# A change to a kernel

A Trainium2 kernel in raw Bass. Each change is traced through the code before it is run; then its result is given, and at the end why.

## The inputs

From the reference program:

~~~python
kernel_name = 'mk_xattn_ffn_d2_seqx_r4_c2a5bc'
~~~

The reference program's inputs, by name, type and shape:

~~~text
x: float32 [2, 1024, 256]
ctx_768: float32 [2, 77, 192]
mask_BxS2_bk0: bool [2, 77]
L0_xattn_ln_x_g: float32 [192]
L0_xattn_ln_x_b: float32 [192]
L0_xattn_ln_l_g: float32 [256]
L0_xattn_ln_l_b: float32 [256]
L0_xattn_qn_g: float32 [64]
L0_xattn_kn_g: float32 [64]
L0_xattn_Wq: float32 [256, 256]
L0_xattn_Wkv: float32 [512, 192]
L0_xattn_Wlkv: float32 [512, 256]
L0_xattn_Wo: float32 [256, 256]
L0_xattn_bo: float32 [256]
L0_ffn_W1: float32 [1024, 256]
L0_ffn_b1: float32 [1024]
L0_ffn_W2: float32 [256, 1024]
L0_ffn_b2: float32 [256]
L0_ffn_scale: float32 []
L1_xattn_Wq: float32 [256, 512]
L1_xattn_Wk: float32 [192, 512]
L1_xattn_Wv: float32 [192, 512]
L1_xattn_Wo: float32 [512, 256]
L1_xattn_bo: float32 [256]
L1_ffn_router_w: float32 [8, 256]
L1_ffn_w1: float32 [8, 256, 1024]
L1_ffn_b1: float32 [8, 1024]
L1_ffn_w2: float32 [8, 1024, 256]
L1_ffn_b2: float32 [8, 256]
~~~

## The kernel

This version passes the check below. Parts that the changes do not touch are left out, as marked.

~~~python
from contextlib import ExitStack
import concourse.bass as bass
from concourse import mybir
F32 = mybir.dt.float32
F32R = mybir.dt.float32r
BF16 = mybir.dt.bfloat16
I32 = mybir.dt.int32
U32 = mybir.dt.uint32
U8 = mybir.dt.uint8
ALU = mybir.AluOpType
ACT = mybir.ActivationFunctionType
AX = mybir.AxisListType
B, S, D, DC, SC = 2, 1024, 256, 192, 77
NT = B * S // 128
H0, DH = 4, 64
# ... lines 16 to 21 left out
SIZE = {F32: 4, F32R: 4, I32: 4, U32: 4, BF16: 2, U8: 1}
HEADS = [(b, h) for b in range(B) for h in range(H0)]
COLS = [(0, 128), (128, 128), (256, 128), (384, 128), (512, 2)]
HALVES = [(0, 256), (256, 258)]
GATHERED = ((0, (0, 1)), (1, (2, 3, 4)))
# ... lines 27 to 35 stand in the diff
    owed = [0.0] * len(sides)
    for _ in main:
        for i, (side, per) in enumerate(sides):
            owed[i] += per
            while owed[i] >= 1.0:
                owed[i] -= 1.0
                next(side, None)
def rows_sent(hi, hf):
    return hi // 2 + (hi % 2 == 1 or hf == 1)
def both(*streams):
    for s_ in streams:
        yield from s_
def spaced(*streams):
    for s_ in streams:
        yield from s_
        yield
def drain(*streams):
    for s_ in both(*streams):
        pass
def idle(n):
    for _ in range(n):
        yield
def last_routes(p2, n4, p3, p4):
    drain(n4)
    for stream in (p2, p2, p3, p4, p3, p3, p4, p4, p2, p3, p3, p4, p4):
        next(stream, None)
    drain(p2, p3, p4)
def build(nc, A, out, y_dram):
    with ExitStack() as root:
# ... lines 65 to 67 left out
        bank = [ps[:, i, :] for i in range(8)]
        base = (nc.sbuf_base + 63) // 64 * 64
        class Arena:
            def __init__(self, at):
                self.at = at
            def __call__(self, name, shape, dt=F32):
                n = 1
                for d in shape[1:]:
                    n *= d
                size = (n * SIZE[dt] + 31) // 32 * 32
                t = nc.alloc_sbuf_tensor_at(name, shape, dt, offset=self.at)
                self.at += size
                assert self.at <= nc.sbuf_usable_end, (name, self.at)
                return t
# ... lines 82 to 101 left out
        RP = Arena(R0.at)
        wqk = [RP(f"wqk{i}", [128, 2, 512], F32R)[:, :, :] for i in range(2)]
        wv = [RP(f"wv{i}", [128, 2, 256], F32R)[:, :, :] for i in range(2)]
        wc = RP("wc", [128, 2, 512])
        ctx0 = RP("ctx0", [SC, B, DC])
        lxg = RP("lxg", [128, 2])
        lxb = RP("lxb", [128, 2])
        ctxT = RP("ctxT", [128, 2, SC + 1])
        qkr = RP("qkr", [128, 4, 256])
        qkn = RP("qkn", [128, 8, 2, 2, DH])
        kcn = RP("kcn", [SC, H0 + 1, DH])
        sq = RP("sq", [128, 2, 512])
        csq = RP("csq", [SC, 256])
        ssq = RP("ssq", [128, 3, 32])
# ... lines 116 to 122 stand in the diff
        QA = RA("QA", [128, H0, S], F32R)
# ... lines 124 to 130 stand in the diff
        mcol = RA("mcol", [SC, B])
# ... lines 132 to 142 stand in the diff
                  Arena(ot_at + 4160)("wqk_in1", [128, 2, 256])[:, :, :]]
        s2 = Arena(R0.at)
        w1 = s2("w1", [128, 2, FF])
        lrow = s2("lrow", [128, 16, D], F32R)
# ... lines 147 to 159 stand in the diff
        wqT = s3("wqT", [128, 4, D])
        wkv = s3("wkv", [128, 2, 2, 512])
        wo1 = s3("wo1", [128, 4, D])
        cT = s3("cT", [128, 2, B, 80])
        KD = s3("KD", [128, B, 4, 2 * SC])
# ... lines 165 to 168 left out
        assert s3.at <= qa_at
        s3 = Arena(qa_at)
        VW = [s3(f"VW{i}", [128, B, 5, D], F32R) for i in range(2)]
        VD = s3("VD", [128, 4 * 770])
        assert s3.at - 4 * (3080 - 2464) <= qa_at + 32768
# ... lines 174 to 178 left out
        assert s3.at <= wr_at
        sc_at = wr_at - 15 * 1024
        assert s3.at <= sc_at
        sC = Arena(sc_at)
# ... lines 183 to 255 left out
        g_init = sem("g_init")
# ... lines 257 to 261 left out
        g_wlo = sem("g_wlo")
# ... lines 263 to 284 left out
        p_pv = sem("p_pv")
# ... lines 286 to 314 left out
        v_init = sem("v_init")
# ... lines 316 to 320 left out
        v_ot = sem("v_ot")
# ... lines 322 to 351 left out
        a_vc = sem("a_vc")
        a_sq = sem("a_sq")
        a_raw = sem("a_raw")
        a_v = sem("a_v")
# ... lines 356 to 360 left out
        a_exp = sem("a_exp")
# ... lines 362 to 375 left out
        a_wh = sem("a_wh")
        a_yT = sem("a_yT")
        NORM = {k: i + 1 for i, k in enumerate(
            [("ln", 0), ("ln", 1), ("ctx", 0), ("ln", 2), ("ln", 3), ("ctx", 1)] + [("lnf", g) for g in range(4)]
# ... lines 380 to 388 stand in the diff
                    busy[b] = None
            def warm(m, n):
                clear(m)
                for _ in range(n):
                    pe.transpose(bank[m][:, 0:128], ident[:, :], ident[:, :])
            def three(o, pairs):
                calls = [(l[1], r[0]) for l, r in pairs] + [(l[0], r[1]) for l, r in pairs] + [(l[0], r[0]) for l, r in pairs]
                for n, (l, r) in enumerate(calls):
                    op = pe.matmul(o, l, r, start=n == 0, stop=n == len(calls) - 1)
                return op
            def transposed(src, call, pick, done):
                for k in range(2):
                    b = pick(k)
                    clear(b)
# ... lines 403 to 405 left out
                    busy[b] = done(k)
                    yield
            def ln(b, pick):
                for g in (2 * b, 2 * b + 1):
                    yield from idle(5)
# ... lines 411 to 440 left out
            def project(b, p, j, m):
# ... lines 442 to 445 left out
                if b == 0 and j == 0:
                    pe.wait_ge(a_whi, 3 * p + 1)
                    pe.wait_ge(g_wlo, 3 * p + 1)
                two_tiles(b, j, m, wqk[0][:, :, w], wqk[1][:, :, w]).then_inc(p_qk, 1)
            def values(b, j, m):
                clear(m)
                if b == 0 and j == 0:
                    pe.wait_ge(a_whi, 2)
                    pe.wait_ge(g_wlo, 2)
# ... lines 455 to 478 left out
            def head(b, h, pick):
                H = 4 * b + h
                for gi in range(2):
                    m = at_bank["head", H, gi] = pick(2 * gi)
                    clear(m)
                    if H == 1:
                        pe.wait_ge(v_init, 2)
# ... lines 486 to 513 left out
            def max_row(hi, hf):
                clear(0)
                pe.wait_ge(v_mr, 2 * hi + hf + 1)
                pe.transpose(ps[0:4, 0, 0:128], mx[:, hi % 2, 4 * hf:4 * hf + 4], ident[:, :]).then_inc(p_mT, 1)
                busy[0] = (a_mrt, 2 * hi + hf + 1)
            def wo_tile(hi, qt):
                h, m = hi % H0, 2 if hi < 7 else LAST_WO[qt]
                c = slice(128 * qt, 128 * qt + 128)
                clear(m)
                if qt % 4 == 0:
                    pe.wait_ge(v_ot, 2 * hi + qt // 4 + 1)
                if hi == 0 and qt == 0:
                    pe.wait_ge(a_whi, 3)
                    pe.wait_ge(g_wlo, 3)
                three(bank[m][:, 0:258], [((OT[0][:, c], OT[1][:, c]), (wo[0][:, h, :], wo[1][:, h, :]))]).then_inc(p_wo, 1)
                busy[m] = (v_x, 8 * hi + qt + 1)
            def attention(hi):
                b, h = HEADS[hi]
                units = [(hf, kt) for hf in range(2) for kt in range(9)]
                def pv(u):
                    hf, kt = units[u]
                    K = 128 if kt < 8 else SC
                    if kt == 0:
                        clear(6 + hf)
                    pe.wait_ge(a_exp, 18 * hi + u + 1)
                    if hf == 0 and kt == 0 and h == 0:
                        pe.wait_ge(a_v, 4 * b + 4)
                        pe.wait_ge(a_vc, 2 * b + 2)
                    pe.matmul(bank[6 + hf][0:65, :], VA[b][0:K, kt, h, :], PT[u % 4][0:K, :], start=kt == 0,
# ... lines 543 to 552 stand in the diff
                    clear(m)
                    if u == 0:
                        pe.wait_ge(v_ka, 2 * hi + 2)
                        pe.wait_ge(a_kb, 2 * hi + 2)
                        pe.wait_ge(a_kc, hi + 1)
                    if kt == 0 and hi + hf == 0:
                        pe.wait_ge(a_mrt, 1)
                    elif kt == 0:
# ... lines 561 to 569 stand in the diff
                        max_row(0, 1)
                    when = MAX_AT if hi == 0 else range(0, 16, 2)
                    if hi < 7 and u in when:
                        max_tile(hi + 1, when.index(u))
                    if hi < 7 and u == (11 if hi == 0 else 9):
                        max_row(hi + 1, 0)
                    if hi < 7 and u == 17:
                        max_row(hi + 1, 1)
# ... lines 578 to 584 stand in the diff
                pe.wait_ge(v_z, 4 + g + 1)
                yield from transposed(yb[g % 2], 4 + g, pick, lambda k: (v_xt, 2 * (4 + g) + k + 1))
            def w1_lora(b, pick):
                for n in range(4):
                    k, a = divmod(n, 2)
                    m = pick(n)
                    clear(m)
# ... lines 592 to 598 left out
                    busy[m] = (v_we, 4 * b + n + 1)
                    yield
            def w2_lora(b, pairs):
                for k in range(2):
                    for m in pairs[k]:
                        clear(m)
# ... lines 605 to 730 left out
            def product(n):
                b, T, m = n // 8, PT1[n % 2], 1 + n % 2
                K = [128, 128, 128, 128, 104]
# ... lines 734 to 737 left out
                three(bank[m][:, 0:256], [((T[0][0:K[c], c, :], T[1][0:K[c], c, :]),
                                           (VW[0][0:K[c], b, c, :], VW[1][0:K[c], b, c, :])) for c in range(5)]).then_inc(p_pv, 1)
# ... lines 740 to 1039 left out
        def vector_program(v):
            made = {"st": 0, "unit": 0}
# ... lines 1042 to 1074 left out
            def halves_x(g, k, src):
# ... lines 1076 to 1079 left out
                v.tensor_tensor(lo, src[:, :], f(hi), ALU.subtract).then_inc(v_xt, 1)
# ... lines 1081 to 1096 left out
            def ctx_centred(b):
                v.wait_ge(g_rstd, NORM["ctx", b])
                v.wait_ge(p_xt, 6 if b else 2)
                v.tensor_scalar(yb[0][0:SC, 0, 0:DC], ctx0[:, b, :], mv[0:SC, 4 * b, 0:1], rs[0:SC, 4 * b:4 * b + 1],
                                ALU.subtract, ALU.mult).then_inc(v_cz, 1)
            def ctx_squares(b):
                v.wait_ge(a_vc, 2 * b + 1)
# ... lines 1104 to 1106 left out
            def ctx_keys(b, m):
                v.wait_ge(g_rc, 3 * b + 1)
                v.wait_ge(a_vc, 2 * b + 2 if b else 1)
                if b:
                    v.wait_ge(p_kc, 4)
                v.tensor_tensor(kcn[:, 0:H0, :], bank[m][0:SC, 0:256].rearrange("p (h d) -> p h d", h=H0),
                                ssc[:, 2, :].unsqueeze(2).to_broadcast([SC, H0, DH]), ALU.mult).then_inc(v_kcn, 1)
# ... lines 1114 to 1148 left out
            def second_squares(i):
                v.wait_ge(a_raw, 5)
                mean_square(4 * i, 4, 1, sq[:, i, :].rearrange("p (t j d) -> p t j d", t=4, j=2)).then_inc(v_mc, 1)
            def second_normalised():
# ... lines 1153 to 1158 left out
                op.then_inc(v_init, 1)
                yield
            def proj(b, p):
                P = 2 * b + p
                for j in range(4):
# ... lines 1164 to 1166 left out
                    if j % 2:
                        v.wait_ge(g_rq, 4 * P + j + 1)
                        if j == 1:
                            v.wait_ge(p_ht, 4 * P)
                        normalised(2 * j - 2, 4, qkr[:, :, :].rearrange("p t n -> p (t n)")).then_inc(v_qkn, 1)
                        yield
            def low_q(H, gi):
                h, c = H % H0, slice(512 * gi, 512 * gi + 512)
                v.wait_ge(a_qa, 2 * H + gi + 1)
                v.tensor_tensor(QB[0:64, h, c], bank[at_bank["head", H, gi]][64:128, :], f(QA[64:128, h, c]),
                                ALU.subtract).then_inc(v_qb, 1)
# ... lines 1178 to 1180 left out
                return v.scalar_tensor_tensor(KA[64:128, h, c], bank[at_bank["head", H, gi]][0:64, :], gg[0:64, 2:3],
                                              f(KA[0:64, h, c]), ALU.mult, ALU.subtract)
            def first_key(H):
                v.wait_ge(a_ka, 2 * H + 1)
                step(v.tensor_copy(kfirst[:, :], bank[at_bank["head", H, 0]][0:64, 0:1]))
            def ctx_kept(H):
# ... lines 1187 to 1189 left out
                v.copy_predicated(kc[0:64, 0:80], mrow[0:64, H // H0, :], kfirst[:, 0:1].to_broadcast([64, 80])).then_inc(v_kx, 1)
# ... lines 1191 to 1195 left out
            def head(b, h):
# ... lines 1197 to 1225 left out
            def wo_tile(hi, qt):
                b, m = hi // H0, 2 if hi < 7 else LAST_WO[qt]
# ... lines 1228 to 1230 left out
                xs = x[:, 8 * b + qt, :]
                v.scalar_tensor_tensor(xs, bank[m][:, 0:256], rec[:, qt:qt + 1], xs, ALU.mult, ALU.add).then_inc(v_x, 1)
            def attention(hi):
                def ot(hi, hf):
                    qc = slice(512 * hf, 512 * hf + 512)
# ... lines 1236 to 1250 stand in the diff
                    yield
                if hi == 7:
# ... lines 1253 to 1259 stand in the diff
                v.wait_ge(g_rstd, NORM["lnf", g])
                if g == 0:
                    v.wait_ge(p_cT, 2)
                else:
                    v.wait_ge(p_xt, (0, 8, 10, 12)[g])
# ... lines 1265 to 1269 left out
                if g % 2 == 0:
# ... lines 1271 to 1274 left out
                    v.tensor_tensor(yl, yb[0][0:17, 0, :], f(yh), ALU.subtract).then_inc(v_lr, 1)
# ... lines 1276 to 1280 left out
            def lnf(g, pick):
                yield from lnf_norm(g)
                yield from lnf_low(g, pick)
            def lower(call, k, half_, m):
                hi, lo = (xt[j][:, k, 512 * half_:512 * half_ + 512] for j in range(2))
                v.wait_ge(a_xt, 2 * (call - 4) + k + 1)
                v.tensor_tensor(lo, bank[m], f(hi), ALU.subtract).then_inc(v_xt, 1)
# ... lines 1288 to 1302 left out
            def w2_lora(b, pairs):
                for k in range(2):
                    yield
                    j = pairs[k][0]
                    for r in range(4):
                        kt = 2 * r + k
# ... lines 1309 to 1326 left out
            def ffn1(g):
                H = hT[g % 2]
                for m in range(8):
                    if m == 0 and g >= 2:
                        v.wait_ge(p_y, 4 * (g - 1))
                    if m % 4 == 1:
                        v.wait_ge(a_g, 8 * g + m + 1)
                        v.tensor_copy(H[0][:, m, :], htmp[m % 3][:, :]).then_inc(v_hh, 1)
                    if m % 2 == 0:
                        v.wait_ge(a_hT, 6 * g + (1, 0, 2, 3, 4, 0, 5, 6)[m])
                        v.tensor_tensor(H[1][:, m, :], htmp[m % 3][:, :], f(H[0][:, m, :]), ALU.subtract).then_inc(v_hT, 1)
# ... lines 1338 to 1353 left out
            def keys_values(pick):
# ... lines 1355 to 1362 left out
                for n in range(8):
# ... lines 1364 to 1366 left out
                    v.tensor_tensor(WK[1][:, b, k, c], bank[pick(n)][:, 0:308], f(WK[0][:, b, k, c]), ALU.subtract).then_inc(v_wk, 1)
                    yield
            def values_out(banks):
# ... lines 1370 to 1372 left out
                for b in range(B):
# ... lines 1374 to 1379 left out
                    for j, c0 in enumerate((0, 2, 4)):
                        n, M = min(c0 + 2, 5) - c0, 128 if c0 < 4 else 104
                        v.wait_ge(a_vw, 3 * b + j + 1)
                        v.tensor_tensor(VW[1][0:M, b, c0:c0 + n, :],
                                        bank[banks[(1 + j) % 2]][0:M, 0:256 * n].rearrange("p (c n) -> p c n", c=n),
                                        f(VW[0][0:M, b, c0:c0 + n, :]), ALU.subtract).then_inc(v_vw, 1)
# ... lines 1386 to 1401 left out
            def scores(n):
# ... lines 1403 to 1409 left out
                v.tensor_tensor(Pb[n % 3][:, 0:616].rearrange("p (u h s) -> p u h s", u=2, h=4), pin,
                                sv.unsqueeze(3).to_broadcast([128, 2, 4, SC]), ALU.subtract).then_inc(v_sub, 1)
            def normed(n):
                v.wait_ge(a_exp, 144 + n + 1)
# ... lines 1414 to 1546 left out
            sd, wl, ln_ = last_wo(), both(idle(4), w2_lora(0, ((3, 4), (0, 1)))), both(idle(6), lnf_norm(2))
# ... lines 1548 to 1567 left out
            drain(sd, cs_)
            for g in range(1, 3):
# ... lines 1570 to 1572 left out
                drain(qs, rs_)
# ... lines 1574 to 1628 left out
            v.tensor_scalar(posf, posf, 1.0, None, ALU.subtract).then_inc(v_sel, 1)
# ... lines 1630 to 1666 left out
            def gathered(ex):
                gT = GT[ex % 2]
                for n in range(4):
# ... lines 1670 to 1673 left out
                    v.tensor_tensor(gT[1][:, k, cs], bank[2 + k][:, 0:w_], f(gT[0][:, k, cs]), ALU.subtract).then_inc(v_gT, 1)
# ... lines 1675 to 1690 left out
            drain(index(0), gathered(0))
# ... lines 1692 to 1694 left out
            for ex in range(NE):
                side_ = both(gathered(ex + 1) if ex + 1 < NE else idle(0), index(ex + 2) if ex + 2 < NE else idle(0))
                for m in range(8):
# ... lines 1698 to 1703 left out
                    v.tensor_tensor(he[1][:, m, :], het[m % 2][:, :], f(he[0][:, m, :]), ALU.subtract).then_inc(v_he, 1)
                    next(second, None)
                for n_ in range(4):
                    next(side_, None)
                    next(side_, None)
                    if n_ == 0 and ex + 1 < NE:
                        v.wait_ge(a_wh, 2 + 6 * ex + 1)
                        v.tensor_tensor(wh1[1][:, 0:1024], wr[0][:, 0:1024], f(wh1[0][:, 0:1024]), ALU.subtract).then_inc(v_wh, 1)
# ... lines 1712 to 1716 left out
                drain(side_)
                if ex + 1 < NE:
                    w2n, c = wh2[(ex + 1) % 2], slice(1024, 2048)
                    v.wait_ge(a_wh, 2 + 6 * ex + 6)
                    v.tensor_tensor(w2n[1][:, c], wr[1][:, c], f(w2n[0][:, c]), ALU.subtract).then_inc(v_wh, 1)
                row_out(ex, 1)
# ... lines 1723 to 1729 stand in the diff
                for g in (2 * b, 2 * b + 1):
                    yield from idle(5)
                    for k in range(2):
                        a.wait_ge(p_xt, 2 * g + k + 1)
                        if g:
                            a.wait_ge(v_xt, 2 * (g - 1) + k + 1)
                        a.activation(tsp[k][:, :], bank[pick(k)], ACT.Identity, bias=lnb[:, k:k + 1],
                                     scale=lng[:, k:k + 1]).then_inc(a_tsp, 1)
                        yield
            def affine(g, k, m, dst):
                a.wait_ge(p_xt, 2 * g + k + 1)
                a.activation(dst[:, :], bank[m], ACT.Identity, bias=lnb[:, k:k + 1], scale=lng[:, k:k + 1]).then_inc(a_tsp, 1)
            def ctx_turned(b, m):
# ... lines 1743 to 1745 left out
                a.activation(ctxT[:, 0, 0:SC], bank[m][:, 0:SC], ACT.Identity, bias=lxb[:, 0:1], scale=lxg[:, 0:1])
                a.activation(ctxT[0:64, 1, 0:SC], bank[m][0:64, 128:128 + SC], ACT.Identity, bias=lxb[0:64, 1:2],
                             scale=lxg[0:64, 1:2]).then_inc(a_cT, 1)
            def ctx_squares(b, m):
# ... lines 1750 to 1752 left out
                a.activation(csq[:, :], bank[m][0:SC, 0:256], ACT.Square).then_inc(a_vc, 1)
            def ctx_values(b, m):
                a.wait_ge(p_kv, 2 * b + 2)
                copy(VA[b][0:SC, 8, :, 0:64], bank[m][0:SC, 256:512].rearrange("p (h d) -> p h d", h=H0)).then_inc(a_vc, 1)
# ... lines 1757 to 1764 left out
            def values(b, j, m):
                a.wait_ge(p_v, 4 * b + j + 1)
                copy(VA[b][:, 2 * j:2 * j + 2, :, 0:64],
                     bank[m].rearrange("p (t h d) -> p t h d", t=2, h=H0)).then_inc(a_v, 1)
# ... lines 1769 to 1773 left out
            def proj(b, p):
                P = 2 * b + p
                for j in range(4):
# ... lines 1777 to 1779 left out
                    if P == 1 and j == 0:
                        a.wait_ge(v_init, 2)
                    if j % 2 == 0:
                        a.wait_ge(v_qkn, 2 * P + j // 2)
# ... lines 1784 to 1796 left out
            def high_k(H, gi):
                a.wait_ge(p_ht, 2 * H + gi + 1)
                copy(KA[0:64, H % H0, 512 * gi:512 * gi + 512], bank[at_bank["head", H, gi]][0:64, :], gg[0:64, 2:3]).then_inc(a_ka, 1)
            def again_k(H, gi):
                h, c = H % H0, slice(512 * gi, 512 * gi + 512)
                a.wait_ge(a_ka, 2 * H + gi + 1)
                copy(KB[0:64, h, c], f(KA[0:64, h, c])).then_inc(a_kb, 1)
            def high_ctx(H):
# ... lines 1805 to 1807 left out
                copy(KB[0:64, h, 1024:1104], kc[0:64, 0:80], gg[0:64, 2:3]).then_inc(a_kc, 1)
            def head(b, h):
                H = 4 * b + h
                if b:
                    a.wait_ge(p_pv, 18 * (h + 1))
# ... lines 1813 to 1829 left out
            def max_row(hi, hf):
                i = hi % 2
                a.wait_ge(p_mT, 2 * hi + hf + 1)
                if hi >= 2 and rows_sent(hi - 2, hf):
                    a.wait_ge(d_mrow[2 * i + hf], 16 * rows_sent(hi - 2, hf))
# ... lines 1835 to 1840 stand in the diff
                    if hi:
                        a.wait_ge(p_wo, 8 * (hi - 1) + 4 * hf + 4)
                    elif hf == 0:
# ... lines 1844 to 1863 stand in the diff
                        max_row(hi + 1, 0)
                    if hi < 7 and u == 17:
                        max_row(hi + 1, 1)
                    yield
                if hi == 7:
                    ot(hi, 1)
                made["unit"] = 0
            def upper(call, k, half_, m):
                a.wait_ge(p_xt, 2 * call + k + 1)
                copy(xt[0][:, k, 512 * half_:512 * half_ + 512], bank[m]).then_inc(a_xt, 1)
            def lnf(g, pick):
                yield from idle(5)
                if g == 0:
                    a.wait_ge(p_qk, 16)
                if g == 2:
                    a.wait_ge(p_h, 16)
                for k in range(2):
                    upper(4 + g, k, g % 2, pick(k))
                    yield
            def w1_lora(b):
                for n in range(4):
# ... lines 1885 to 1888 left out
                    copy(w1e[0][:, k, c], tsp[1 - n % 2][:, :]).then_inc(a_we, 1)
                    yield
            def w2_lora(b):
                for k in range(2):
                    yield
                    for r in (1, 3):
                        kt = 2 * r + k
# ... lines 1896 to 1898 left out
                        copy(w2e[0][:, kt - 2:kt + 1:2, :], tsp[r // 2][:, :].rearrange("p (r n) -> p r n", r=2)).then_inc(a_w2e, 1)
                        yield
            def ffn1(g, banks):
                H = hT[g % 2]
                for m in range(8):
# ... lines 1904 to 1909 left out
                    a.activation(htmp[m % 3][:, :], bank[banks[m % len(banks)]], ACT.Gelu, bias=b1c[:, m:m + 1]).then_inc(a_g, 1)
                    if m == 0 and g >= 2:
                        a.wait_ge(p_y, 4 * (g - 1))
                    if m % 4 != 1:
                        a.wait_ge(a_g, 8 * g + m + 1)
                        copy(H[0][:, m, :], htmp[m % 3][:, :]).then_inc(a_hT, 1)
                    yield
            def keys_values(pick):
                yield from idle(6)
                a.wait_ge(g_hT, 16)
                for n in range(8):
                    b, k, c = n // 4, n // 2 % 2, slice(308 * (n % 2), 308 * (n % 2) + 308)
                    a.wait_ge(p_wk, n + 1)
                    copy(WK[0][:, b, k, c], bank[pick(n)][:, 0:308]).then_inc(a_wk, 1)
# ... lines 1924 to 1952 left out
            def exps(n):
                a.wait_ge(v_sub, n + 1)
                a.activation(Pb[n % 3][:, 0:616], Pb[n % 3][:, 0:616], ACT.Exp, scale=DH ** -0.5).then_inc(a_exp, 1)
            def attention1(g):
# ... lines 1957 to 1962 left out
                for t in range(4):
# ... lines 1964 to 1966 left out
                    if n >= 2:
                        a.wait_ge(p_pv, 144 + n - 1)
                    copy(PT1[n % 2][0][:, :, :], src).then_inc(a_pT, 1)
# ... lines 1970 to 1989 left out
            def route_pick(r, turn, rb):
                t0, n = ROUTE[r]
                if r < 3:
                    for k in range(2):
# ... lines 1994 to 1996 left out
                        copy(xf[:, k, :], bank[turn[k % len(turn)]]).then_inc(a_xf, 1)
# ... lines 1998 to 2007 left out
                a.activation(ls, ls, ACT.Exp).then_inc(a_el, 1)
                yield
                if r >= 2:
                    c = 128 * (t0 - 8)
                    a.wait_ge(p_repT, r - 1)
                    copy(scT[:, c:c + 128 * n], bank[rb][:, 0:128 * n]).then_inc(a_scT, 1)
                yield
            def halved(dst, src, landed):
                a.wait_ge(*landed)
                copy(dst, src).then_inc(a_whi, 1)
# ... lines 2018 to 2023 left out
            def second_squares():
                a.wait_ge(a_raw, 4)
                a.wait_ge(v_ms, 4)
                a.activation(sq[:, :, :].rearrange("p a n -> p (a n)"), qkr[:, :, :].rearrange("p a n -> p (a n)"),
                             ACT.Square).then_inc(a_raw, 1)
# ... lines 2029 to 2040 left out
            a.wait_ge(v_init, 1)
# ... lines 2042 to 2060 left out
            copy(QB[64:65, 0, 0:512], bank[0][64:65, :], -1.0).then_inc(a_mrt, 1)
# ... lines 2062 to 2066 left out
            for hi in range(8):
                merge(attention(hi), (beside[hi], SIDE_RATE[hi]))
                drain(beside[hi])
# ... lines 2070 to 2073 left out
            drain(sd)
            drain(lnf(2, two), w1_lora(1), lnf(3, two))
# ... lines 2076 to 2078 left out
            drain(sd)
# ... lines 2080 to 2084 left out
            drain(sd, vw_)
            sd, ns_ = queries(1, q_), norm_n(2)
            merge(attention1(0), (sd, 0.6), (ns_, 0.8))
            drain(sd, ns_)
            for g in range(1, 3):
# ... lines 2090 to 2093 left out
                drain(qs, ns_, rs_)
# ... lines 2095 to 2097 left out
            def gathered(ex):
                for n in range(4):
# ... lines 2100 to 2104 left out
                    copy(GT[ex % 2][0][:, k, c0:c0 + w_], bank[2 + k][:, 0:w_]).then_inc(a_gT, 1)
# ... lines 2106 to 2108 left out
            for j, w_ in enumerate((wh1, wh2[0])):
                a.wait_ge(d_we[j], 16)
                copy(w_[0][:, :], wr[j][:, :]).then_inc(a_wh, 1)
            drain(gathered(0))
            for ex in range(NE):
                side_ = gathered(ex + 1) if ex + 1 < NE else idle(0)
                for m in range(8):
# ... lines 2116 to 2122 left out
                    a.activation(het[m % 2][:, :], flat[:, at_:at_ + 514], ACT.Gelu, bias=b1e[:, ex, m:m + 1]).then_inc(a_g, 1)
                    if m % 4 != 3:
# ... lines 2125 to 2127 left out
                        copy(he[0][:, m, :], het[m % 2][:, :]).then_inc(a_he, 1)
                for s in range(4):
                    next(side_, None)
                    next(side_, None)
                    if ex + 1 < NE and s < 3:
# ... lines 2133 to 2140 left out
                        for i in range(2):
                            if s == 0:
                                c = slice(1024 * i, 1024 * i + 1024)
                                copy(wh1[0][:, c], wr[0][:, c]).then_inc(a_wh, 1)
                            else:
                                c = slice(1024 * (s - 1) + 512 * i, 1024 * (s - 1) + 512 * i + 512)
                                copy(w2n[:, c], wr[1][:, c]).then_inc(a_wh, 1)
                    if s < 2:
# ... lines 2149 to 2151 left out
                        a.activation(yT[:, s, :], bank[s][:, 0:258], ACT.Identity, bias=b2e[:, ex, s:s + 1]).then_inc(a_yT, 1)
                    next(side_, None)
                    next(side_, None)
                drain(side_)
        def gpsimd_program(g_):
            made = {"st": 0}
# ... lines 2158 to 2160 left out
            def settle():
                g_.wait_ge(g_st, made["st"])
            def factors(k, n0, n, P=128):
                g_.wait_ge(v_var, NORM[k])
                g_.tensor_tensor(rs[0:P, n0:n0 + n], rs[0:P, n0:n0 + n], half[0:P, 0:n], ALU.pow).then_inc(g_rstd, 1)
# ... lines 2166 to 2168 left out
            def proj(P):
                for j in range(4):
                    c = slice(8 * j, 8 * j + 8)
                    g_.wait_ge(v_ms, 4 * P + j + 1)
# ... lines 2173 to 2177 left out
            def low(dst, src, high, n):
                g_.wait_ge(a_whi, n)
                g_.tensor_tensor(dst, src, f(high), ALU.subtract).then_inc(g_wlo, 1)
            def root_c(b):
                g_.wait_ge(v_mc, 3 * b + 1)
                g_.tensor_tensor(ssc[:, 2, :], ssc[:, 1, :], half[0:SC, 0:4], ALU.pow).then_inc(g_rc, 1)
# ... lines 2184 to 2189 stand in the diff
                add_row(g)
            def w1_lora(b):
                for n in range(4):
                    k, c = n // 2, slice(512 * (n % 2), 512 * (n % 2) + 512)
                    g_.wait_ge(a_we, 4 * b + n + 1)
                    g_.tensor_tensor(w1e[1][:, k, c], tsp[1 - n % 2][:, :], f(w1e[0][:, k, c]), ALU.subtract).then_inc(g_w1e, 1)
            def w2_lora(b):
                for k in range(2):
                    yield
                    for r in (1, 3):
                        w_ = slice(2 * r + k - 2, 2 * r + k + 1, 2)
                        g_.wait_ge(a_w2e, 4 * b + 2 * k + r // 2 + 1)
                        g_.tensor_tensor(w2e[1][:, w_, :], tsp[r // 2][:, :].rearrange("p (r n) -> p r n", r=2), f(w2e[0][:, w_, :]),
                                         ALU.subtract).then_inc(g_w2e, 1)
                        yield
            def ffn1(g):
                H = hT[g % 2]
                for m in range(8):
                    if m % 2:
# ... lines 2209 to 2212 left out
                        g_.tensor_tensor(H[1][:, m, :], htmp[m % 3][:, :], f(H[0][:, m, :]), ALU.subtract).then_inc(g_hT, 1)
# ... lines 2214 to 2295 left out
            g_.memset(ident[:, :], 0.0).then_inc(g_init, 1)
            g_.wait_ge(g_init, 1)
            g_.affine_select(out=ident[:, :], in_=ident[:, :], compare_op=ALU.not_equal, fill=1.0, base=0, pattern=[[-1, 128]],
                             channel_multiplier=1).then_inc(g_init, 1)
            g_.memset(half[:, :], -0.5).then_inc(g_init, 1)
            g_.wait_ge(g_init, 3)
            g_.memset(f(KB[64:65, :, :]), 1.0).then_inc(g_init, 1)
            g_.wait_ge(g_init, 4)
            for va in VA:
                g_.memset(va[:, :, :, 64:65], 1.0).then_inc(g_init, 1)
            g_.wait_ge(g_init, 3)
            factors(("ln", 0), 0, 4)
            factors(("ln", 1), 4, 4)
            low(wqk[1][:, :, 0:256], wqk_in[0], wqk[0][:, :, 0:256], 1)
            factors(("ctx", 0), 0, 1, SC)
# ... lines 2311 to 2313 left out
            step(g_.memset(wo_in[64:65, 1:H0, 0:256], 0.0))
# ... lines 2315 to 2325 left out
            low(wqk[1][:, :, 256:512], wqk_in[1], wqk[0][:, :, 256:512], 4)
            proj(1)
            for g in (2, 3):
                factors(("ln", g), 4 * g, 4)
            factors(("ctx", 1), 4, 1, SC)
# ... lines 2331 to 2336 stand in the diff
            g_.wait_ge(v_kcn, 2)
# ... lines 2338 to 2345 stand in the diff
                factors(("lnf", 2), 8, 4)
                yield
            sd, ln_ = both(idle(4), w2_lora(0)), third()
            merge(ffn1(0), (sd, 1.0), (ln_, 1.0))
            merge(ffn1(1), (sd, 1.0), (ln_, 1.0))
            drain(sd)
            lnf(2)
            w1_lora(1)
            lnf(3)
# ... lines 2355 to 2357 left out
            drain(sd)
# ... lines 2359 to 2370 left out
            drain(norm_n(2))
# ... lines 2372 to 2374 left out
            drain(norm_n(3))
            cs_ = constants()
            merge(attention1(0), (cs_, 0.5))
            drain(cs_)
            for g in range(1, 3):
                rs_ = both(idle(6 if g == 1 else 3), route_norm(g - 1), idle(3 if g == 1 else 6), route_pick(g - 1))
                merge(attention1(g), (rs_, 1.0))
                drain(rs_)
# ... lines 2383 to 2412 left out
            for ex in range(NE):
                if ex + 1 < NE:
                    c = slice(1024, 2048)
                    g_.wait_ge(a_wh, 2 + 6 * ex + 2)
                    g_.tensor_tensor(wh1[1][:, c], wr[0][:, c], f(wh1[0][:, c]), ALU.subtract).then_inc(g_wh, 1)
# ... lines 2418 to 2421 left out
                if ex + 1 < NE:
                    w2n = wh2[(ex + 1) % 2]
                    for i in range(2):
                        c = slice(512 * i, 512 * i + 512)
                        g_.wait_ge(a_wh, 2 + 6 * ex + 2 + i + 1)
                        g_.tensor_tensor(w2n[1][:, c], wr[1][:, c], f(w2n[0][:, c]), ALU.subtract).then_inc(g_wh, 1)
# ... lines 2428 to 2435 left out
        def sync_program(sp):
            def load_x(g):
                sp.dma_start(x[:, 4 * g:4 * g + 4, :], A["x"][4 * g:4 * g + 4].rearrange("t p d -> p t d")).then_inc(d_x[g], 16)
            def max_row(hi, hf):
                i, h, c = hi % 2, hi % H0, slice(512 * hf, 512 * hf + 512)
                sp.wait_ge(a_mrt, 2 * hi + hf + 1)
                if hi >= H0 and hf == 0:
                    sp.wait_ge(p_pv, 18 * (h + 1))
                sp.dma_start(f(QB[64:65, h, c].rearrange("p (a q) -> p a q", a=4)), f(mrt[i][hf][:, :])).then_inc(d_mrow[2 * i + hf], 16)
# ... lines 2445 to 2498 left out
            sp.wait_ge(p_pv, 144)
            sp.wait_ge(v_ot, 16)
# ... lines 2501 to 2553 left out
    I = {k: np.asarray(v) for k, v in inputs.items()}
# ... lines 2555 to 2598 left out
~~~

## The check

Each version is built for the chip and then run in the instruction-level simulator with its race detector on. The run must end, and the outputs must be finite and agree with the reference within bounds. A version can fail by a data race, a semaphore race, a deadlock, NaN or inf, wrong values, a read of memory that it has not written, or a refusal by the build. The simulator fills memory that was never written with NaN and refuses most reads of bytes that still belong to an earlier tile.

## Change 1, to the kernel above

~~~diff
--- before.py
+++ after.py
@@ -27,9 +27,18 @@
 AHEAD = 3
 ROUTE = [(0, 4), (4, 4), (8, 4), (12, 2), (14, 2)]
 LEAVE = (2, 3, 4, 0, 1)
+SPLIT = (5, 6, 7)
 MAX_AT = (6, 7, 9, 10, 12, 13, 15, 16)
 LAST_WO = (0, 1, 2, 0, 1, 0, 1, 2)
 SIDE_RATE = (1.85, 1.4, 1.45, 1.0, 1.15, 1.0, 1.0, 1.0)
+def split_at(hi, u):
+    return 18 * (hi - SPLIT[0]) + u
+def side_bank(hi, u, n):
+    if n % 2 == 0:
+        return 3
+    if (hi - 1 in SPLIT and u < 5) or (hi in SPLIT and 9 <= u < 13):
+        return 3
+    return 7 if u < 9 else 6
 def f(ap):
     return ap.bitcast(F32)
 def merge(main, *sides):
@@ -116,7 +125,7 @@
         ssc = RP("ssc", [SC, 3, H0])
         kc = RP("kc", [128, 82])
         kfirst = RP("kfirst", [64, 1])
-        RA = Arena(RP.at + 8928)
+        RA = Arena(RP.at + 8896)
         wo_at = RA.at
         wo = [RA(f"wo{i}", [65, H0, 258], F32R)[:, :, :] for i in range(2)]
         qa_at = RA.at
@@ -124,7 +133,10 @@
         QB = RA("QB", [65, H0, S], F32R)
         KA = RA("KA", [128, H0, NK], F32R)
         KB = RA("KB", [65, H0, NK], F32R)
+        va_at = RA.at
         VA = [RA(f"VA{i}", [128, 9, H0, 65]) for i in range(2)]
+        VH = Arena(va_at)("VH", [128, 9, H0, 65], F32R)
+        VL = Arena(va_at + 9376)("VL", [128, 9, H0, 65], F32R)
         gg = RA("gg", [128, 3])
         mrow = RA("mrow", [128, B, 80], U8)
         mcol8 = RA("mcol8", [SC, B], U8)
@@ -132,11 +144,14 @@
         mx = RA("mx", [128, 2, 8])
         mxp = RA("mxp", [128, 8, 2])
         mrt = [[RA(f"mrt{i}{j}", [4, 128], F32R) for j in range(2)] for i in range(2)]
+        pt_at = RA.at
         PT = [RA(f"PT{i}", [128, 512]) for i in range(4)]
+        PL = [Arena(pt_at + 2048 * i)(f"PL{i}", [128, 512], F32R) for i in range(4)]
         ot_at = RA.at
         OT = [RA(f"OT{j}", [65, S], F32R) for j in range(2)]
         wo_in = Arena(ot_at)("wo_in", [65, H0, 258])[:, :, :]
         rec = RA("rec", [128, 8])
+        ph_at = RA.at
         tsp2 = [PT[0], PT[3]]
         wv_in = PT[1][:, :].rearrange("p (k n) -> p k n", k=2)
         wqk_in = [PT[2][:, :].rearrange("p (k n) -> p k n", k=2),
@@ -147,13 +162,14 @@
         w1e = [s2(f"w1e{i}", [128, 2, FF], F32R) for i in range(2)]
         b1c = s2("b1c", [128, 8])
         scl = s2("scl", [128, 1])
-        htmp2 = s2("htmp2", [128, 512])
-        assert s2.at <= wo_at
+        PH = [Arena(s2.at + i)(f"PH{n}", [128, 512], F32R) for n, i in enumerate((0, 2048))]
+        assert s2.at + 4096 <= wo_at
+        PH.append(Arena(ph_at)("PH2", [128, 512], F32R))
         s2 = Arena(qa_at)
         hT = [[s2(f"hT{j}{i}", [128, 8, 512], F32R) for i in range(2)] for j in range(2)]
         w2 = s2("w2", [128, 8, D])
         w2e = [s2(f"w2e{i}", [128, 8, D], F32R) for i in range(2)]
-        htmp = [s2(f"htmp{i}", [128, 512]) for i in range(2)] + [htmp2]
+        htmp = [s2(f"htmp{i}", [128, 512]) for i in range(3)]
         lsp = s2("lsp", [17, 512])
         rows17 = [t[0:17, :] for t in (tsp[1], lsp)]
         s3 = Arena(R0.at)
@@ -380,9 +396,9 @@
             + [("n", g) for g in range(4)] + [("r", r) for r in range(5)])}
         def tensor_program(pe):
             busy = [None] * 8
-            at = {"unit": 0}
+            at = {"unit": 0, "head": 0}
             def side(n):
-                return (3, 7 if at["unit"] < 9 else 6)[n % 2]
+                return side_bank(at["head"], at["unit"], n)
             def clear(b):
                 if busy[b]:
                     pe.wait_ge(*busy[b])
@@ -543,10 +559,32 @@
                               stop=kt == 8).then_inc(p_pv, 1)
                     if kt == 8:
                         busy[6 + hf] = (v_ot, 2 * hi + hf + 1)
+                def pv_high(u):
+                    hf, kt = units[u]
+                    K = 128 if kt < 8 else SC
+                    if kt == 0:
+                        clear(6 + hf)
+                    if hi == SPLIT[0] and u == 0:
+                        pe.wait_ge(g_wlo, 7)
+                    pe.wait_ge(a_exp, 18 * hi + u + 1)
+                    for n, V in enumerate((VL, VH)):
+                        pe.matmul(bank[6 + hf][0:65, :], V[0:K, kt, h, :], PH[split_at(hi, u) % 3][0:K, :],
+                                  start=kt == 0 and n == 0, stop=False)
+                def pv_low(hi, u):
+                    hf, kt = units[u]
+                    K = 128 if kt < 8 else SC
+                    if hi < 7:
+                        pe.wait_ge(g_wlo, 7 + split_at(hi, u) + 1)
+                    else:
+                        pe.wait_ge(v_init, 2 + u + 1)
+                    pe.matmul(bank[6 + hf][0:65, :], VH[0:K, kt, HEADS[hi][1], :], PL[u % 4][0:K, :], start=False,
+                              stop=kt == 8).then_inc(p_pv, 1)
+                    if kt == 8:
+                        busy[6 + hf] = (v_ot, 2 * hi + hf + 1)
                 if hi == 0:
                     pe.wait_ge(g_init, 6)
                 for u, (hf, kt) in enumerate(units):
-                    at["unit"] = u
+                    at["unit"], at["head"] = u, hi
                     K = 128 if kt < 8 else SC
                     ks, qc = slice(128 * kt, 128 * kt + K), slice(512 * hf, 512 * hf + 512)
                     m = 4 + u % 2
@@ -561,9 +599,18 @@
                         pe.wait_ge(d_mrow[2 * (hi % 2) + hf], 16 * rows_sent(hi, hf))
                     pe.matmul(bank[m][0:K, :], KA[:, h, ks], QA[:, h, qc], start=True, stop=False)
                     pe.matmul(bank[m][0:K, :], KB[:, h, ks], QB[:, h, qc], start=False, stop=True).then_inc(p_s, 1)
-                    busy[m] = (a_exp, 18 * hi + u + 1)
-                    if u:
-                        pv(u - 1)
+                    if hi in SPLIT:
+                        busy[m] = (a_raw, 8 + split_at(hi, u) + 1)
+                        if u:
+                            pv_high(u - 1)
+                        if u >= 3:
+                            pv_low(hi, u - 3)
+                        elif hi > SPLIT[0]:
+                            pv_low(hi - 1, u + 15)
+                    else:
+                        busy[m] = (a_exp, 18 * hi + u + 1)
+                        if u:
+                            pv(u - 1)
                     if hi == 0 and u < 4:
                         max_tile(0, 4 + u)
                     if hi == 0 and u == 6:
@@ -578,7 +625,13 @@
                     if hi and u % 2 and u < 16:
                         wo_tile(hi - 1, u // 2)
                     yield
-                pv(17)
+                if hi in SPLIT:
+                    pv_high(17)
+                else:
+                    pv(17)
+                if hi == 7:
+                    for u in range(15, 18):
+                        pv_low(hi, u)
                 at["unit"] = 0
             def lnf(g, pick):
                 yield from idle(1 if g == 2 else 5)
@@ -1236,15 +1289,20 @@
                     v.wait_ge(a_ot, 2 * hi + hf + 1)
                     v.tensor_tensor(OT[1][:, qc], bank[6 + hf][0:65, :], f(OT[0][:, qc]), ALU.subtract).then_inc(v_ot, 1)
                 for u in range(18):
-                    made["unit"] = u
-                    if u == 9:
+                    made["unit"], made["head"] = u, hi
+                    if hi == 7:
+                        K = 128 if u % 9 < 8 else SC
+                        v.wait_ge(a_raw, 8 + split_at(hi, u) + 1)
+                        v.tensor_tensor(PL[u % 4][0:K, :], PT[u % 4][0:K, :], f(PH[split_at(hi, u) % 3][0:K, :]),
+                                        ALU.subtract).then_inc(v_init, 1)
+                    if u == (12 if hi in SPLIT else 9):
                         ot(hi, 0)
                     if hi == 0 and u < 4:
                         max_tile(0, 4 + u)
                     when = MAX_AT if hi == 0 else range(0, 16, 2)
                     if hi < 7 and u in when:
                         max_tile(hi + 1, when.index(u))
-                    if hi and u == 0:
+                    if hi and u == (3 if hi - 1 in SPLIT else 0):
                         ot(hi - 1, 1)
                     if hi and u % 2 and u < 16:
                         wo_tile(hi - 1, u // 2)
@@ -1253,7 +1311,7 @@
                     ot(hi, 1)
                 made["unit"] = 0
             def side(n):
-                return (3, 7 if made["unit"] < 9 else 6)[n % 2]
+                return side_bank(made["head"], made["unit"], n)
             def lnf_norm(g):
                 v.wait_ge(v_x, (32, 32, 60, 64)[g])
                 yield from norm(("lnf", g), lambda i: x[:, 4 * g + i, :], 4 * g, 4)
@@ -1723,7 +1781,7 @@
         def scalar_program(a):
             made = {"unit": 0}
             def side(n):
-                return (3, 7 if made["unit"] < 9 else 6)[n % 2]
+                return side_bank(made["head"], made["unit"], n)
             def copy(dst, src, scale=1.0):
                 return a.activation(dst, src, ACT.Copy, scale=scale)
             def ln(b, pick):
@@ -1835,6 +1893,14 @@
                 copy(mrt[i][hf][:, :], ps[0:4, 0, 0:128], -1.0).then_inc(a_mrt, 1)
             def attention(hi):
                 b = hi // H0
+                def values_high(h):
+                    if h == 1:
+                        a.wait_ge(p_pv, 72)
+                        a.wait_ge(a_v, 8)
+                        a.wait_ge(a_vc, 4)
+                        a.wait_ge(g_init, 6)
+                    copy(VH[:, 0:8, h, :], VA[1][:, 0:8, h, :])
+                    copy(VH[0:SC, 8, h, :], VA[1][0:SC, 8, h, :]).then_inc(a_raw, 1)
                 def ot(hi, hf):
                     qc = slice(512 * hf, 512 * hf + 512)
                     a.wait_ge(p_pv, 18 * hi + 9 * hf + 9)
@@ -1844,20 +1910,32 @@
                         a.wait_ge(g_wlo, 3)
                     copy(OT[0][:, qc], bank[6 + hf][0:65, :]).then_inc(a_ot, 1)
                 for u in range(18):
-                    made["unit"] = u
+                    made["unit"], made["head"] = u, hi
                     n, K = 18 * hi + u, 128 if u % 9 < 8 else SC
                     a.wait_ge(p_s, n + 1)
                     if n == 0:
                         a.wait_ge(v_xt, 4)
                         a.wait_ge(g_wlo, 2)
-                    if n >= 4:
+                    bias_ = 0.0 if K == 128 else mcol[:, b:b + 1]
+                    if hi in SPLIT:
+                        k = split_at(hi, u)
+                        if 3 <= k < 39:
+                            a.wait_ge(g_wlo, 7 + k - 2)
+                        elif k >= 39:
+                            a.wait_ge(v_init, 2 + k - 38)
+                        a.activation(PH[k % 3][0:K, :], bank[4 + u % 2][0:K, :], ACT.Exp, bias=bias_).then_inc(a_exp, 1)
                         a.wait_ge(p_pv, n - 3)
-                    a.activation(PT[u % 4][0:K, :], bank[4 + u % 2][0:K, :], ACT.Exp,
-                                 bias=0.0 if K == 128 else mcol[:, b:b + 1]).then_inc(a_exp, 1)
-                    if hi and u == 0:
+                        a.activation(PT[u % 4][0:K, :], bank[4 + u % 2][0:K, :], ACT.Exp, bias=bias_).then_inc(a_raw, 1)
+                    else:
+                        if n >= 4:
+                            a.wait_ge(p_pv, n - 3)
+                        a.activation(PT[u % 4][0:K, :], bank[4 + u % 2][0:K, :], ACT.Exp, bias=bias_).then_inc(a_exp, 1)
+                    if hi and u == (3 if hi - 1 in SPLIT else 0):
                         ot(hi - 1, 1)
-                    if u == 9:
+                    if u == (12 if hi in SPLIT else 9):
                         ot(hi, 0)
+                    if hi == SPLIT[0] - 1 and u in (4, 6, 8):
+                        values_high(u // 2 - 1)
                     if hi == 0 and u == 6:
                         max_row(0, 1)
                     if hi < 7 and u == (11 if hi == 0 else 9):
@@ -2184,6 +2262,8 @@
             def lnf(g):
                 if g != 2:
                     factors(("lnf", g), 4 * g, 4)
+                lnf_row(g)
+            def lnf_row(g):
                 g_.wait_ge(v_z, 4 + g + 1)
                 if g % 2 == 0:
                     g_.wait_ge(v_lr, g // 2 + 1)
@@ -2331,6 +2411,25 @@
             root_c(1)
             proj(2)
             proj(3)
+            for h in range(1, H0):
+                g_.wait_ge(a_raw, 5 + h)
+                for P, k in ((128, slice(0, 8)), (SC, slice(8, 9))):
+                    op = g_.tensor_tensor(VL[0:P, k, h, :], VA[1][0:P, k, h, :], f(VH[0:P, k, h, :]), ALU.subtract)
+                op.then_inc(g_wlo, 1)
+            def exponentials_low(hi):
+                for u in range(18):
+                    K = 128 if u % 9 < 8 else SC
+                    g_.wait_ge(a_raw, 8 + split_at(hi, u) + 1)
+                    g_.tensor_tensor(PL[u % 4][0:K, :], PT[u % 4][0:K, :], f(PH[split_at(hi, u) % 3][0:K, :]),
+                                     ALU.subtract).then_inc(g_wlo, 1)
+                    yield
+            def lnf_beside(g):
+                yield from idle(2)
+                factors(("lnf", g), 4 * g, 4)
+                yield from idle(2)
+                lnf_row(g)
+                yield from idle(3)
+            drain(exponentials_low(5))
             g_.wait_ge(d_rows, 64)
             g_.wait_ge(p_qk, 16)
             g_.wait_ge(p_v, 8)
@@ -2338,8 +2437,9 @@
             g_.wait_ge(v_qkn, 8)
             g_.wait_ge(p_ht, 16)
             g_.memset(f(lrow[:, :, :]), 0.0).then_inc(g_zero, 1)
-            lnf(0)
-            lnf(1)
+            ln_ = spaced(lnf_beside(0), lnf_beside(1))
+            merge(exponentials_low(6), (ln_, SIDE_RATE[6]))
+            drain(ln_)
             w1_lora(0)
             def third():
                 yield from idle(9)
~~~

### Trace

1. Inventory of the hunks, in order.
 - Constants: `SPLIT = (5, 6, 7)`, `split_at` (0..53) and `side_bank`, choosing banks 3, 6 or 7.
 - Layout: RA moves down 32 bytes. `VH`/`VL` overlay `VA`, `PL` overlays `PT`, and there are three `PH` buffers. `htmp` gets its third tile at the qa_at arena, so `lsp` moves.
 - PE: `side`, `pv_high`, `pv_low`, `busy[m]` on a_raw, and the tail after unit 17.
 - Vector: `PL` for head 7 with v_init, and `ot` moved to units 12 and 3.
 - Scalar: `made["head"]`, `values_high`, and two exponentials per split unit.
 - GpSimd: `lnf_row`, the `VL` loop, `exponentials_low`, `lnf_beside`.

2. Layout. Relative to R0, RP ends at 38144: 37760 through `ssc`, then 352 and 32. wo_at is therefore 47040. `s2` up to `scl` is 8192+16384+16384+64 = 41024, and two PH tiles reach 45120, which is below 47040. They sit above `kfirst`, in bytes no printed RP tensor owns. `PH2` follows `rec`; its top limit is checked by Arena, but the total depends on omitted lines.

3. Does `VL` destroy something live? One VA is 9·4·65·4 = 9360 bytes, padded to 9376. So `VH` is `VA[0]` and `VL` is `VA[1]`. `values_high(1)` waits `p_pv, 72`, which is all of heads 0..3, plus a_v 8 and a_vc 4. Head 4 reads only h=0 of `VA[1]`, while the loop changes h=1..3 in place. The ones column copies to 1 in VH and 0 in VL. Closed.

4. Counts for V. Prior a_raw ends at 5, as `second_squares` on vector waits `a_raw, 5`. The `values_high` calls give 6, 7, 8, and GpSimd waits `5 + h`, i.e. 6, 7, 8. `low` reached 4 on g_wlo, and the loop brings it to 7. PE waits `g_wlo, 7` at head 5, unit 0. These match.

5. Dtypes. VH, PH, VL and PL are written as F32R by ACT, GpSimd or vector, all into SBUF. The matmuls pair F32R with F32R, with 65 output partitions and 512 columns in one bank. GpSimd touches no PSUM operand. The one-bank output and GpSimd's keeping off PSUM are legal by the Trainium skill's PSUM page.

6. `PH[k % 3]` reuse. Scalar at k from 3 to 38 waits `g_wlo, 7 + k - 2`, exactly the increment of unit k-3, and from k = 39 it waits `v_init, 2 + k - 38`, again the increment of unit k-3. PE's `pv_high(k-3)` has no increment of its own. Scalar also waits `p_s, n+1`, however, and score u is issued after `pv_high(u-2)`. The Trainium skill's TensorE page states that matmuls start and end in program order, so unit k-3 has been read. At k=18 the wait is 23, which is unit 15, the previous user of PH[0]. Closed.

7. Score banks 4 and 5. `busy[m] = (a_raw, 8 + split_at(hi, u) + 1)` waits for the second exponential. Unit 0 of head 5 is a_raw 9, and head 7 unit 17 is 62. Every split unit increments once after 8. Closed.

8. Banks 6 and 7. `pv_low(hi, 8)` is issued at u=11 and `ot(hi,0)` is taken at 12. `pv_low(hi-1, 17)` is issued at u=2 and `ot(hi-1,1)` at 3. `side_bank` keeps off bank 6 until u=13 and off bank 7 until u=5. Heads 6 and 7 with unit 0 give bank 3 after the loop. Head 5 with unit 0 gives 7, which matters only if a side step remains there; the `beside` list is omitted.

9. `PT`/`PL` slots inside one head. Head 5, u=4, n=94: scalar waits `p_pv, n - 3` = 91, meaning unit 90 (5,0) was consumed by `pv_low`. Slot 4%4 = 0 was last used by (5,0). Correct. Head 5, u=17, n=107: the wait is 104, i.e. unit 103 = (5,13), slot 1, the same slot as 17. Correct.

10. Slots entering head 5. At u=0, n=90, slot 0 was last used by (4,16), n=88, yet the wait is only 87. Is that open? Head 4 is not split: `pv(16)` is issued at its u=17 and `pv(17)` at its end, both before score 90. The `p_s, 91` wait with in-order matmuls covers them.

11. Slots entering head 6. The slot is `u % 4` with u restarting, and 18 % 4 = 2, so distance four in n is not the same slot here. At u=0, n=108, k=18, scalar writes `PT[0]`. The previous user of slot 0 is (5,16), n=106. Its readers are GpSimd, `PL[0] = PT[0] - PH[16 % 3]` (g_wlo 24), and PE's `pv_low(5, 16)` (p_pv 107).

12. What scalar waits for before that write:
 - `p_s, 109`;
 - `g_wlo, 7 + 18 - 2` = 23, which is unit 15 of head 5;
 - `p_pv, 105`, which is unit 104 = (5,14).
 None reaches g_wlo 24 or p_pv 107.

13. Does p_s close it, as in step 10? In head 5, PE at u=17 issues `pv_low(5, 14)`; after the loop it issues only `pv_high(17)`. The trailing `pv_low` loop is under `if hi == 7`. Then come score (6,0), with p_s 109, and `pv_low(5, 15)`. `pv_low(5, 16)` comes in iteration u=1 of head 6, after score (6,1) and `pv_high(6, 0)`. So p_s 109 lies before the read of `PL[0]` in program order and proves nothing about it.

14. Could PE be forced ahead instead? At u=1 `pv_high(0)` waits `a_exp, 109`. Scalar issues that increment on PH[0] just ahead of the write to `PT[0]`. PE's `pv_low(5,16)` therefore follows the first exponential of (6,0), and the second exponential follows it too, with nothing between the two. They touch the same bytes, pt_at..pt_at+2048. The Arena alias gives no ordering.

15. Unit 1 of head 6 repeats it. Scalar waits p_pv 106 (unit 105 = (5,15)) and writes `PT[1]`, whose previous user is (5,17), read at PE's u=2. That needs p_pv 108. The boundary 6 to 7 has the same shape: at n=126 the wait is 123, while (6,16) needs 125.

16. Remaining places. `lsp` now spans qa_at+96256..98304. With NK taken as 1104, `OT[0]` starts at 97472, an overlap of 832 bytes. The lines writing `lsp` are omitted, so nothing is drawn from it. GpSimd finishing head 5 before `lnf_beside(0)` depends on the omitted `beside` list.

17. Weighing. The fault of steps 11 to 14 lies in printed lines and holds on every schedule: ACT's write of `PT[0]` at head 6, unit 0 is unordered with PE's read of `PL[0]` for head 5, unit 16, and with GpSimd's pass over it. Wrong sums could follow, but the race detector should speak first. The forecast is a data race in SBUF at the change from head 5 to head 6.

Verdict before the run: it fails with a data race (chance of passing: 4 in 100).

### Result

The version failed with a data race.

~~~text
RaceCondition: Single-core race (core 0)
WRITE(PT0_109) without proper synchronization with prior op WRITE(PL0_113) which is Pool instruction #69, but this WRITE is only synchronized with Pool instructions through #68.
Prior Instruction I-10901 :  PL TensorTensor wait:S[a_raw]>=25 out=[dt.float32r@PL0_113_set:[[512, 128], [1, 512]]] in=[dt.float32@PT0_109_set:[[512, 128], [1, 512]], dt.float32@PH1_129_set:[[512, 128], [1, 512]]] op=AluOpType.subtract  update:S[g_wlo]++1
Current Instruction I-9704 : ACT Activation wait:S[p_pv]>=105 out=[dt.float32@PT0_109_set:[[512, 128], [1, 512]]] in=[dt.float32@ps_set+2048:[[4096, 128], [1, 512]], 0, 1, 0] func=ActivationFunctionType.Exp  update:S[a_raw]++1
~~~

## Trying a fix

Steps 11 to 13 found this fault. Pool #69, waiting `a_raw` >= 25, writes `PL[0]` for head 5, unit 16; the ACT write of `PT[0]` behind `p_pv` >= 105 is head 6, unit 0. Indexing slots by `split_at(hi, u) % 4` makes every reuse four units apart.

~~~diff
--- before.py
+++ after.py
@@ -578,5 +578,5 @@
                     else:
                         pe.wait_ge(v_init, 2 + u + 1)
-                    pe.matmul(bank[6 + hf][0:65, :], VH[0:K, kt, HEADS[hi][1], :], PL[u % 4][0:K, :], start=False,
+                    pe.matmul(bank[6 + hf][0:65, :], VH[0:K, kt, HEADS[hi][1], :], PL[split_at(hi, u) % 4][0:K, :], start=False,
                               stop=kt == 8).then_inc(p_pv, 1)
                     if kt == 8:
@@ -1294,5 +1294,6 @@
                         K = 128 if u % 9 < 8 else SC
                         v.wait_ge(a_raw, 8 + split_at(hi, u) + 1)
-                        v.tensor_tensor(PL[u % 4][0:K, :], PT[u % 4][0:K, :], f(PH[split_at(hi, u) % 3][0:K, :]),
+                        s_ = split_at(hi, u) % 4
+                        v.tensor_tensor(PL[s_][0:K, :], PT[s_][0:K, :], f(PH[split_at(hi, u) % 3][0:K, :]),
                                         ALU.subtract).then_inc(v_init, 1)
                     if u == (12 if hi in SPLIT else 9):
@@ -1926,5 +1927,5 @@
                         a.activation(PH[k % 3][0:K, :], bank[4 + u % 2][0:K, :], ACT.Exp, bias=bias_).then_inc(a_exp, 1)
                         a.wait_ge(p_pv, n - 3)
-                        a.activation(PT[u % 4][0:K, :], bank[4 + u % 2][0:K, :], ACT.Exp, bias=bias_).then_inc(a_raw, 1)
+                        a.activation(PT[k % 4][0:K, :], bank[4 + u % 2][0:K, :], ACT.Exp, bias=bias_).then_inc(a_raw, 1)
                     else:
                         if n >= 4:
@@ -2421,5 +2422,6 @@
                     K = 128 if u % 9 < 8 else SC
                     g_.wait_ge(a_raw, 8 + split_at(hi, u) + 1)
-                    g_.tensor_tensor(PL[u % 4][0:K, :], PT[u % 4][0:K, :], f(PH[split_at(hi, u) % 3][0:K, :]),
+                    s_ = split_at(hi, u) % 4
+                    g_.tensor_tensor(PL[s_][0:K, :], PT[s_][0:K, :], f(PH[split_at(hi, u) % 3][0:K, :]),
                                      ALU.subtract).then_inc(g_wlo, 1)
                     yield
~~~

At k=18 the slot is 2, last used by k=14, whose `pv_low` gives `p_pv` 105, the count already waited for; k=36 takes slot 0 from k=32 with `p_pv` 123. That read waited for the Pool subtraction, so both writers are ordered. Head 5 still starts at slot 0, covered by `p_s`. No count, space or bank changes. The remaining risk is a hidden fault in the moved `lsp` or the side streams, which rest on omitted lines. Chance of passing: 84 in 100.

The patched version passed the check.

The run confirms that the reported race is gone and that no other fault stops the check; the patched version was not run on a chip. The patch cures the fault: it adds no wait and gives up no overlap and no part of the change. "every reuse four units apart" holds from `split_at` 4 on: head 5, unit 0 reuses slot 0 two units after head 4, unit 16, covered by `p_s`. No single hunk was tested alone.

## Why change 1 failed

By itself, a wait for unit n - 4 protects a rotating buffer only if the slot's previous user is unit n - 4 or earlier. The kernel before the change broke that spacing at each head as well, but `pv` lagged the scores by one unit, and in-order matmuls let `p_s` cover the missing ones; `pv_low` lags by three. The rule comes from the code's counts. The Trainium skill's architecture page calls unsynchronised concurrent access by engines a real hazard, so a chip could also give wrong sums; not run.

The trace in hindsight. The forecast was right, and by the real cause. Steps 11 and 12 decided it, and step 13 rightly excluded the cover that closed step 10. The message names the Pool pair; the PE read of the same bytes, which the trace also found unordered, is not named. Step 15's second pairs have the same cause, and the patched version's new index removes them. Steps 2, 8 and 16 left points open on omitted lines (the top of `PH2`, the `beside` list, the writers of `lsp`). The patch leaves those parts unchanged and passes, which settles them for the check only. The last sentence of step 16 is wrong as written: `drain(exponentials_low(5))` stands before `lnf_beside(0)` in the printed GpSimd program, so GpSimd issues all of head 5 first whatever the `beside` list holds. The list could decide whether another engine needs the result of `lnf_beside(0)` sooner.

To carry over. When a change lengthens the lag between filling a rotating buffer and its last read, test the slot index across each restart of the loop counter. Compare the previous user of that slot with the unit that each wait actually proves.
